# A change to a kernel

A Trainium2 kernel in Tile. Each change is traced through the code before it is run; then its result is given, and at the end why.

## The inputs

From the reference program:

~~~python
kernel_name = 'mk_conv_preact_d2_conv_nhwc192_2ff76a'
~~~

The reference program's inputs, by name, type and shape:

~~~text
x: float32 [4, 64, 64, 192]
L0_conv_in_proj_weight: float32 [768, 192]
L0_conv_out_proj_weight: float32 [192, 384]
L0_conv_x_proj_weight: float32 [4, 44, 384]
L0_conv_dt_projs_weight: float32 [4, 384, 12]
L0_conv_dt_projs_bias: float32 [4, 384]
L0_conv_A_logs: float32 [1536, 16]
L0_conv_Ds: float32 [1536]
L0_conv_out_norm_weight: float32 [384]
L0_conv_out_norm_bias: float32 [384]
L1_conv_W_in: float32 [192, 768]
L1_conv_conv_w: float32 [384, 1, 3, 3]
L1_conv_conv_b: float32 [384]
L1_conv_W_x: float32 [384, 44]
L1_conv_W_dt: float32 [12, 384]
L1_conv_b_dt: float32 [384]
L1_conv_A_log: float32 [384, 16]
L1_conv_D_param: float32 [384]
L1_conv_W_out: float32 [384, 192]
L1_conv_gamma: float32 [384]
L1_conv_beta: float32 [384]
~~~

## The kernel

This version passes the check below. Parts that the changes do not touch are left out, as marked.

~~~python
import math
from contextlib import ExitStack
import numpy as np
import concourse.bass as bass
import concourse.tile as tile
from concourse import mybir
from concourse._compat import with_exitstack
F32 = mybir.dt.float32
AF = mybir.ActivationFunctionType
ALU = mybir.AluOpType
NB, HW, CH = 4, 64, 192
L = HW * HW
DI, NS, DR, KD = 384, 16, 12, 4
ND = DI // 128
CB, NC2 = 96, 2
LC = 512
NCH = L // LC
NG = 2
NXD = DR + 2 * NS
NX = 64
NJ = LC // 128
SEG = 128
# ... lines 23 to 29 stand in the diff
W = NB * DI
SHIFT = 2.5
REACH = 118.0
def bc(ap, axis, n):
    ap = ap.unsqueeze(axis)
    shape = list(ap.shape)
    shape[axis] = n
    return ap.to_broadcast(shape)
class Layer:
    def __init__(self, tc, ctx, consts, second, w, scratch, alive=None):
# ... lines 40 to 42 left out
        self.ident, self.group, self.onesm, self.one = consts
        self.xg_dram, self.bc_pool = scratch
        self.n_xp = 1 if second else KD
        wp = ctx.enter_context(tc.tile_pool(name=f"w{second:d}", bufs=1))
        def load(name, shape):
            t = wp.tile(shape, F32, name=f"{name}_{second:d}")
            nc.sync.dma_start(t, w[name])
            return t
        self.w_xp = load("w_xp", [128, ND, self.n_xp, NXD])
        self.w_dt = load("w_dt", [DR, self.n_xp, DI])
# ... lines 53 to 77 left out
    def run(self, src, dst):
        tc = self.tc
        with tc.tile_pool(name="u", bufs=1) as pu:
            self.u = pu.tile([128, ND, L], F32, name="u")
            self.project(src)
            with tc.tile_pool(name="y", bufs=1) as py:
# ... lines 84 to 86 left out
    def project(self, src):
        nc, tc, second = self.tc.nc, self.tc, self.second
        with ExitStack() as ctx:
# ... lines 90 to 122 left out
            for t in range(NCH):
                for i in range(NC2):
                    part = xT[:, i, t * LC : (t + 1) * LC]
# ... lines 126 to 205 left out
                xd = pv.tile([NXD, LC], F32, name="xd")
# ... lines 207 to 210 left out
                e = pv.tile([128, ND, LC], F32, name="dtu")
                w = pv.tile([128, ND, LC], F32, name="cum", bufs=2 if second else 1)
# ... lines 213 to 242 left out
                        end = pv.tile([128, ND, 1], F32, name="end")
                        nc.vector.tensor_mul(end, last(cum, k), self.A_max.unsqueeze(2))
                        top = pv.tile([128, 1], F32, name="top")
# ... lines 246 to 259 left out
                yp = [ps_y.tile([128, LC], F32, name="yp") for _ in range(ND)]
# ... lines 261 to 370 left out
class Stage:
# ... lines 372 to 398 left out
        nc.scalar.activation(rs, rs, AF.Sqrt, bias=self.gn_eps[:CB])
# ... lines 400 to 423 left out
    def load_y(self, y, t, py, pl, pos):
# ... lines 425 to 436 left out
    def finish_steps(self, batches, sbuf, banks, pc):
        nc = self.tc.nc
        py, pz, pl, ps, pw = sbuf
# ... lines 440 to 443 left out
        def start(y):
            r = [[self.load_y(y, t, py, pl, pos)] for t in range(NCH)]
            for lo, hi in ((0, 2), (2, NCH)):
# ... lines 447 to 459 left out
                for t in range(lo, hi):
                    part = slice((t - lo) * NJ, (t - lo + 1) * NJ)
# ... lines 462 to 468 left out
        def gated(zg, yt, rs, off):
            for j in range(NJ):
                part = yt[:, j, :]
# ... lines 472 to 500 left out
        v = gated(zgs.pop(0), *ready[0][0])
        for i, (b, t) in enumerate(flat):
            if i + 2 < len(flat):
                b2, t2 = flat[i + 2]
                zgs.append(load_gate(batches[b2][3], t2))
# ... lines 506 to 508 left out
            if i + 1 < len(flat):
                b1, t1 = flat[i + 1]
                more = gated(zgs.pop(0), *ready[b1][t1])
            out(batches[b][0], batches[b][1], t, v)
            v = more
            yield True
class FirstLayer(Stage):
    def __init__(self, tc, ctx, consts, w, dram, good):
        nc = tc.nc
# ... lines 518 to 524 stand in the diff
            nc.sync.dma_start(t, w[name])
            return t
# ... lines 527 to 541 stand in the diff
        nc.vector.tensor_scalar_mul(self.tri, self.tri, a_col)
        self.dsum = wp.tile([128, DI], F32, name="dsum_f")
        with tc.tile_pool(name="d4", bufs=1) as pd:
            d4 = pd.tile([128, KD, DI], F32, name="d4")
            nc.sync.dma_start(d4, w["D_rows"].partition_broadcast(128))
            nc.vector.tensor_add(self.dsum, d4[:, 0, :], d4[:, 1, :])
            nc.vector.tensor_add(self.dsum, self.dsum, d4[:, 2, :])
            nc.vector.tensor_add(self.dsum, self.dsum, d4[:, 3, :])
            a_log = pd.tile([128, KD, ND, NS], F32, name="a_log")
            nc.sync.dma_start(a_log, w["A_log"])
            ref = pd.tile([128, KD], F32, name="a_ref")
            nc.sync.dma_start(ref, w["a_ref"].partition_broadcast(128))
            ln_n = pd.tile([128, NS], F32, name="ln_n")
            nc.sync.dma_start(ln_n, w["ln_n"].partition_broadcast(128))
            for k in range(KD):
                nc.vector.tensor_scalar(a_log[:, k], a_log[:, k], ref[:, k : k + 1], None, ALU.subtract)
            nc.vector.tensor_tensor(a_log, a_log, bc(bc(ln_n, 1, KD), 2, ND), ALU.subtract)
            nc.vector.tensor_mul(a_log, a_log, a_log)
            nc.vector.tensor_scalar(a_log, a_log, 1e-12, None, ALU.is_le)
            top = pd.tile([128, 1], F32, name="a_top")
            nc.vector.tensor_reduce(top, a_log.rearrange("p k d n -> p (k d n)"), mybir.AxisListType.X, ALU.min)
            nc.vector.tensor_tensor(self.good, self.good, top, ALU.min)
# ... lines 564 to 572 stand in the diff
        self.reach()
        self.finish([(src, dst, (self.y_row[:, b, :], self.y_col[:, b, :]), gates[b]) for b, (src, dst) in enumerate(zip(srcs, dsts))])
    def load_y(self, y, t, py, pl, pos):
        nc = self.tc.nc
        yt = py.tile([128, NJ, DI], F32, name="yt")
        nc.sync.dma_start(yt, pos(y[0], t))
        yc = pl.tile([128, NJ, DI], F32, name="yc")
        n = LC // HW
        v = y[1].rearrange("(w h) e -> h w e", h=HW)[t * n : (t + 1) * n].rearrange("(j s) w e -> s w j e", s=2)
        for s in range(2):
            nc.sync.dma_start(yc[s * HW : (s + 1) * HW], v[s])
        nc.gpsimd.tensor_tensor(yt, yt, yc, ALU.add)
        return yt
    def inspect(self, var, ps):
        nc = self.tc.nc
        n = var.shape[1]
        ok = ps.tile([128, n], F32, name=f"ok{n}")
        nc.vector.tensor_scalar(ok, var, 3.0e38, None, ALU.is_le)
        low = ps.tile([128, 1], F32, name="low")
        nc.vector.tensor_reduce(low, ok, mybir.AxisListType.X, ALU.min)
        nc.vector.tensor_tensor(self.good, self.good, low, ALU.min)
# ... lines 594 to 604 stand in the diff
        nc, tc = self.tc.nc, self.tc
        with ExitStack() as ctx:
            pool = lambda name, bufs, **k: ctx.enter_context(tc.tile_pool(name=name, bufs=bufs, **k))
            px, pl, ps, p2, p1 = pool("xT", 2), pool("ld", 3), pool("st", 2), pool("pp2", 2), pool("pp1", 1)
            pm = pool("pm", 3, space=bass.MemoryType.PSUM)
            pt = pool("pt", 2, space=bass.MemoryType.PSUM)
            pq = pool("pq", 2, space=bass.MemoryType.PSUM)
            pb = pool("pb", 1, space=bass.MemoryType.PSUM)
            rows = LC // HW
            def normed(src):
                self.xT = px.tile([CB, NC2, L], F32, name="xT")
                self.w_in = ps.tile([CB, NC2, 2 * DI], F32, name="w_in")
                self.bias = ps.tile([128, 2 * ND], F32, name="bias")
                self.norm(src, pl, ps, pt)
                return self.xT, self.w_in, self.bias
            ready = normed(srcs[0])
            for b, gate in enumerate(gates):
                xT, w_in, bias = ready
                xw = p1.tile([64, L], F32, name="xw")
# ... lines 624 to 626 left out
                for t in range(NCH):
                    if t == NCH // 2 and b + 1 < NB:
                        ready = normed(srcs[b + 1])
                    at = slice(t * LC, (t + 1) * LC)
# ... lines 631 to 637 left out
                    for j in range(NJ):
                        part = slice(j * 128, (j + 1) * 128)
# ... lines 640 to 644 left out
                        for e in range(ND):
                            nc.tensor.matmul(
                                bp[:, j, :], u[:, e, part], self.w_bc[:, e, :], start=(e == 0), stop=(e == ND - 1)
                            )
                    nc.sync.dma_start(spread(self.uT[:, b, :]), ut)
                    nc.sync.dma_start(spread(self.y_row[:, b, :]), du)
                    bt = p2.tile([128, NJ, 128], F32, name="bt")
                    nc.vector.tensor_copy(bt, bp)
                    nc.sync.dma_start(spread(self.bc[:, b, :]), bt)
# ... lines 654 to 656 left out
                    xh = p2.tile([32, LC], F32, name="xh")
                    nc.vector.tensor_copy(xh, xp[:32])
                    nc.sync.dma_start(self.xd[: 2 * DR, b, at], xh[: 2 * DR])
                    to = xw.rearrange("p (w h) -> p h w", h=HW)[32:, t * rows : (t + 1) * rows, :]
                    nc.vector.tensor_copy(to, xp[32:].rearrange("p (h w) -> p h w", w=HW))
                    zg = p2.tile([128, ND, LC], F32, name="zg")
                    for e in range(ND):
                        nc.scalar.activation(zg[:, e, :], in_proj(ND + e, t), AF.Identity, bias=bias[:, ND + e : ND + e + 1])
                    nc.sync.dma_start(gate[t], zg)
                nc.sync.dma_start(self.xd[2 * DR :, b, :], xw[32 : 32 + 2 * DR])
    def scans(self):
# ... lines 668 to 685 stand in the diff
            yold = p1.tile([128, W], F32, name="yold")
# ... lines 687 to 703 stand in the diff
                if k % 2 == 0:
                    return dram[lo : lo + n]
                return dram.rearrange("(h w) b e -> w h b e", w=HW)[lo // HW, lo % HW : lo % HW + n]
# ... lines 707 to 713 stand in the diff
                        at = k // 2 * HALF + k % 2 * (DR + 1)
                        of = xd_dram[i * DR : (i + 1) * DR, :, lo : lo + n]
                        row += k % 2 * RW
# ... lines 717 to 723 stand in the diff
                    for k in range(KD):
                        at = k * 2 * NS
                        for row, lo, n in runs(k, self.r, RW, k % 2 == 1):
                            nc.sync.dma_start(
                                self.b[top(k) + row : top(k) + row + n], place(bc_dram[:, :, at : at + NS], k, lo, n)
                            )
# ... lines 730 to 740 stand in the diff
                    for n, (w, t) in enumerate(terms):
                        for b in range(2):
                            nc.tensor.matmul(
                                self.m[half(b), :DI],
                                w(a, 2 * b + j),
                                t(a, 2 * b + j),
                                start=n == 0,
                                stop=n == len(terms) - 1,
                                skip_group_check=True,
                            )
                def v(self, i):
                    own = lambda a: slice(a * HALF, a * HALF + 2 * (DR + 1))
                    self.swap(i, [(lambda a, b: xd[own(a), b, :], lambda a, b: w_dt[own(a), :])])
                def parts(self, i):
                    if i == 0:
                        self.e = p1.tile([128, W], F32, name="e")
                        self.up = p1.tile([128, W], F32, name="up")
                    nc.scalar.activation(self.e[:, cols(i)], self.m[:, :DI], AF.Abs)
                    nc.scalar.activation(self.up[:, cols(i)], self.m[:, :DI], AF.Relu)
                def exp(self):
                    nc.scalar.activation(self.e, self.e, AF.Exp, scale=-1.0)
                def log(self):
                    self.l = p1.tile([128, W], F32, name="l")
                    nc.scalar.activation(self.l, self.e, AF.Ln, bias=one)
                def plus(self):
# ... lines 766 to 778 stand in the diff
                    nc.vector.tensor_mul(self.dtu[:, cols(i)], self.m[:, :DI], ut[:, cols(i)])
                def keep_dt(self, i):
                    if i == 0:
                        self.dt = p1.tile([128, W], F32, name="dt")
                    nc.scalar.copy(self.dt[:, cols(i)], self.m[:, :DI])
# ... lines 784 to 853 stand in the diff
            plan = {}
            for it in rounds:
                for at, engine, f in it.steps():
                    plan.setdefault((it.r * NS + at, engine), []).append(f)
# ... lines 858 to 954 stand in the diff
        self.name, self.width, self.whole = name, width, whole
        if dram is not None:
            shapes = {"dt": [128, ND, LC], "cum": [128, ND, LC], "dtuT": [128, NJ, DI], "bT": [128, NJ, NS]}
            shapes["rows"] = [NS, LC]
            self.dram = {n: dram.tile(shape, F32, name=f"{n}_{name}") for n, shape in shapes.items()}
    def shapes(self):
        nb = self.width // 128
        return {"dt": [128, ND, self.width], "cum": [128, ND, self.width], "dtuT": [128, nb, DI], "bT": [128, nb, NS]}
    def pieces(self, name, t):
        if self.whole is None:
            return [(t, self.dram[name])]
        of, n, r = self.whole.dram[name], self.width // KD, []
        if name in ("dt", "cum"):
            to = t.rearrange("p d (h k w) -> p d h k w", h=2, w=n)
            of = of.rearrange("p d (h k w) -> p d h k w", h=2, w=SEG)
            for d in range(ND):
                for h in range(2):
                    r.append((to[:, d, h], of[:, d, h, :, h * (SEG - n) : h * (SEG - n) + n]))
            return r
        for k in range(KD):
            block, at = divmod(k * n, 128)
# ... lines 976 to 978 left out
    def c_pieces(self, lo, hi, t):
# ... lines 980 to 982 left out
        to = t.rearrange("p (h n k w) -> p h n k w", h=2, n=hi - lo, k=2)
        of = self.whole.dram["rows"][lo:hi, :].rearrange("n (h k w) -> h k n w", h=2, w=SEG)
        at = lambda h: slice(h * (SEG - n), h * (SEG - n) + n)
# ... lines 986 to 991 left out
class SecondLayer(Stage):
    CLASSES = ((0, 1, 2 * SEG), (1, 4, SEG), (4, 8, SEG // 2), (8, 16, SEG // 4))
    def __init__(self, tc, ctx, consts, w, dram, alive):
        nc = tc.nc
        self.tc, self.w, self.alive, self.dram = tc, w, alive, dram
        self.ident, self.group, self.one = consts
        wp = ctx.enter_context(tc.tile_pool(name="ws", bufs=1))
        def load(name, shape):
            t = wp.tile(shape, F32, name=f"{name}_s")
            nc.sync.dma_start(t, w[name])
            return t
        self.w_xp = load("w_xq", [128, ND, 1, NX])
        self.w_dt = load("w_dtb", [DR + 1, 1, DI])
# ... lines 1005 to 1014 left out
        for i, (lo, hi, _) in enumerate(self.CLASSES):
# ... lines 1016 to 1027 left out
        for at in (0, SEG, 3 * SEG - 1, 4 * SEG - 1):
# ... lines 1029 to 1042 left out
    def project(self, batches):
        nc, tc = self.tc.nc, self.tc
        with ExitStack() as ctx:
# ... lines 1046 to 1052 left out
            half = NCH // 2
            def normed(src):
                self.xT = px.tile([CB, NC2, L], F32, name="xT")
                self.w_in = ps.tile([CB, NC2, 2 * DI], F32, name="w_in")
                self.bias = ps.tile([128, 2 * ND], F32, name="bias")
# ... lines 1058 to 1060 left out
            for b, (_, y, gate, uc_dram) in enumerate(batches):
                xT, w_in, bias = ready
# ... lines 1063 to 1081 left out
                        acc = pa.tile([128, nh, HW], F32, name="acc")
# ... lines 1083 to 1141 left out
                xd = p3.tile([NX, LC], F32, name="xd")
# ... lines 1143 to 1156 left out
                cum = p3.tile([128, ND, LC], F32, name="cum")
# ... lines 1158 to 1167 left out
            def test(cum, r):
                for i, (_, _, n) in enumerate(self.CLASSES):
                    if (n > SEG) != r:
                        continue
                    n -= SEG * r
                    end = p2.tile([128, ND, KD], F32, name="end")
                    v = cum.rearrange("p d (k w) -> p d k w", w=SEG)
                    for k, at in ((0, n - 1), (2, SEG - n)):
                        nc.vector.tensor_mul(end[:, :, k : k + 2], v[:, :, k : k + 2, at], bc(self.A_max[:, i], 2, 2))
                    top = p2.tile([128, 1], F32, name="top")
                    nc.vector.tensor_reduce(top, end.rearrange("p d o -> p (d o)"), mybir.AxisListType.X, ALU.max)
                    nc.vector.tensor_max(self.alive, self.alive, top)
# ... lines 1180 to 1211 left out
    def scans(self, batches, ys):
        nc, tc = self.tc.nc, self.tc
        with ExitStack() as ctx:
# ... lines 1215 to 1227 left out
            N, PER = len(flat), len(flat) // len(batches)
            def load(it):
                for name, shape in it.shapes().items():
                    t = p1.tile(shape, F32, name=f"{name}{it.name[0]}")
                    for to, of in it.pieces(name, t):
                        nc.sync.dma_start(to, of)
                    setattr(it, name, t)
            sg, xTs, xs, as_, hs, cs, ends = {}, {}, {}, {}, {}, {}, {}
            each = lambda states: [(i, n, HALF // len(states)) for i, n in enumerate(states)]
            def by_state(g, of, to, func, scale=1.0, bias=0.0):
# ... lines 1238 to 1250 left out
                A = self.A if scale == 1.0 else self.A_half
# ... lines 1252 to 1263 left out
            def decay(g):
                as_[g] = p4.tile([128, ND, LC], F32, name="a")
                by_state(g, flat[g][0].dt, as_[g], AF.Exp)
# ... lines 1267 to 1313 left out
            def add_y(g, b):
                it, states, _ = flat[g]
                w = it.width // KD
                for q in range(b * NJ, (b + 1) * NJ):
                    k, d = divmod(q, ND)
                    rows = slice(0, w) if k < 2 else slice(SEG - w, SEG)
                    for i in range(len(states)):
                        at = k // 2 * HALF + i * 2 * w + k % 2 * w
                        nc.tensor.matmul(
                            yp[b][rows, q % NJ * 128 : (q % NJ + 1) * 128],
                            hs[g][:, d, at : at + w],
                            ident,
                            start=False,
                            stop=g % PER == PER - 1 and i == len(states) - 1,
                            is_transpose=rows.start == 0,
                            skip_group_check=True,
                        )
# ... lines 1331 to 1341 left out
            def end_y(b):
                y = p1.tile([128, NJ, DI], F32, name="ytm")
                for i in range(ND):
                    to = y.rearrange("p j e -> p (j e)")[:, i * LC : (i + 1) * LC]
                    (nc.scalar.copy if i == 1 else nc.vector.tensor_copy)(to, yp[i])
                stores.extend(store(y, b, 0))
            stores = []
            def store(y, b, near):
                far = near + SEG
# ... lines 1351 to 1358 left out
            def store_next():
                to, of = stores.pop(0)
# ... lines 1361 to 1409 left out
def two_layer_vmamba(ctx: ExitStack, tc, x, out, ident, group, w0, w1):
    nc = tc.nc
    cp = ctx.enter_context(tc.tile_pool(name="const", bufs=1))
    dr = ctx.enter_context(tc.tile_pool(name="dram", bufs=1, space=bass.MemoryType.DRAM))
    bc_pool = ctx.enter_context(tc.tile_pool(name="rows", bufs=4, space=bass.MemoryType.DRAM))
    ident_t = cp.tile([128, 128], F32, name="ident")
    nc.sync.dma_start(ident_t, ident)
# ... lines 1417 to 1420 left out
    one = cp.tile([128, 1], F32, name="one")
    nc.vector.memset(one, 1.0)
    mid = [dr.tile([L, CH], F32, name=f"mid{b}") for b in range(NB)]
    gates = [dr.tile([NCH, 128, ND, LC], F32, name=f"gate{b}") for b in range(NB)]
    consts = (ident_t, group_t, onesm, one)
    ys = [dr.tile([L, DI], F32, name=f"y{b}") for b in range(NB)]
    good = cp.tile([128, 1], F32, name="good")
    nc.vector.memset(good, 1.0)
    with ExitStack() as c0:
        dram = (
            dr.tile([L, NB, DI], F32, name="uT"),
            dr.tile([L, NB, KD * 2 * NS], F32, name="bc"),
# ... lines 1433 to 1440 stand in the diff
        layer.run([x[b] for b in range(NB)], mid, gates)
    alive = cp.tile([128, 1], F32, name="alive")
    nc.vector.memset(alive, -3.0e38)
    with ExitStack() as c1:
        layer = SecondLayer(tc, c1, (ident_t, group_t, one), w1, dr, alive)
        layer.run([(mid[b], out[b], ys[b], gates[b]) for b in range(NB)])
    flags = cp.tile([1, 2], mybir.dt.int32, name="flags")
    with tc.tile_pool(name="alive", bufs=1, space=bass.MemoryType.PSUM) as pa:
        top = cp.tile([1, 2], F32, name="top_all")
        for i, t in enumerate((good, alive)):
            row = pa.tile([1, 128], F32, name=f"row{i}")
            nc.tensor.transpose(row, t, ident_t)
            nc.vector.tensor_reduce(top[:, i : i + 1], row, mybir.AxisListType.X, (ALU.min, ALU.max)[i])
        nc.vector.tensor_scalar(top[:, 0:1], top[:, 0:1], 0.5, None, ALU.is_lt)
        nc.vector.tensor_scalar(top[:, 1:2], top[:, 1:2], ALL_ZERO, None, ALU.is_gt)
        nc.vector.tensor_max(top[:, 1:2], top[:, 0:1], top[:, 1:2])
        nc.vector.tensor_copy(flags, top)
    bad, more = (
        nc.values_load(flags[:, i : i + 1], min_val=0, max_val=1, skip_runtime_bounds_check_because="it is 0 or 1")
# ... lines 1460 to 1471 left out
def _arrays(i):
    c = lambda a: np.ascontiguousarray(a)
    a = {name: np.asarray(v) for name, v in i.items()}
    order = list(range(DR)) + [DR + t * NS + n for n in range(NS) for t in range(2)]
# ... lines 1476 to 1505 left out
    at = {0: 0, 2: DR, 1: 32, 3: 32 + DR}
    xd = np.zeros((64, DI), np.float32)
    for k in range(KD):
        xd[at[k] : at[k] + DR] = x0[k, :DR]
    r["w0_w_xd"] = c(xd.reshape(64, ND, 128).transpose(2, 1, 0))
    r["w0_w_bc"] = c(x0[:, DR:].reshape(KD * 2 * NS, ND, 128).transpose(2, 1, 0))
    one = np.zeros((NX, 1), np.float32)
    one[DR] = 1
    rows = lambda k: k // 2 * HALF + k % 2 * (DR + 1)
    cols = lambda k: k // 2 * HALF + k % 2 * RW
    wd, grid = np.zeros((128, DI), np.float32), np.zeros((128, NB, HALF), np.float32)
    steps, which = np.zeros((128, 128), np.float32), np.zeros(128, int)
    for k in range(KD):
        wd[rows(k) : rows(k) + DR] = f("dt_projs_weight")[k].T
        wd[rows(k) + DR] = f("dt_projs_bias")[k]
        grid[rows(k) + DR, :, k % 2 * RW : k % 2 * RW + RW] = 1
# ... lines 1522 to 1535 stand in the diff
    states = np.arange(1, NS + 1)
    r["w0_ln_n"] = np.log(states).astype(np.float32)[None]
    r["w0_b_last"] = c(np.broadcast_to(np.exp(-SHIFT * states).astype(np.float32), (128, NB, NS)))
    xp = np.zeros((NX, DI), np.float32)
    x1 = s("W_x").T
    xp[:DR], xp[32:48], xp[48:] = x1[:DR], x1[DR : DR + NS], x1[DR + NS :]
    r["w1_w_xq"] = c(xp.reshape(1, NX, ND, 128).transpose(3, 2, 0, 1))
    r["w1_x_bias"] = one
    r["w1_w_dtb"] = c(np.concatenate([s("W_dt"), s("b_dt")[None]], axis=0)[:, None, :])
    r["w1_D_rows"] = c(s("D_param")[None])
    r["w0_D_rows"] = c(f("Ds").reshape(KD, DI))
# ... lines 1547 to 1564 left out
~~~

## The check

Each version is built for the chip and then run in the instruction-level simulator with its race detector on. The run must end, and the outputs must be finite and agree with the reference within bounds. A version can fail by a data race, a semaphore race, a deadlock, NaN or inf, wrong values, a read of memory that it has not written, or a refusal by the build. The simulator fills memory that was never written with NaN and refuses most reads of bytes that still belong to an earlier tile. Tile gives a tile its slot at its first write; tiles of one tag take their slots in the order in which the code first writes them, while other ready work may be reordered; a deadlock over slots is found when the kernel is built.

## Change 1, to the kernel above

~~~diff
--- before.py
+++ after.py
@@ -23,7 +23,7 @@
 LN_1E12 = math.log(1e12)
 GN_EPS = 1e-5
 ALL_ZERO = -105.0
-RW = 31
+RW = 30
 NR = -(-L // RW)
 HALF = 64
 ND2 = 2 * DI
@@ -518,7 +518,7 @@
         self.tc, self.w = tc, w
         self.ident, self.group, self.one = consts
         self.good = good
-        self.uT, self.bc, self.xd, self.y_row, self.y_col, self.tot, self.carry, self.zeros = dram
+        self.uT, self.bc, self.xd, self.y_row, self.y_col, self.carry, self.zeros = dram
         wp = ctx.enter_context(tc.tile_pool(name="wf", bufs=1))
         def load(name, shape):
             t = wp.tile(shape, F32, name=f"{name}_f")
@@ -527,15 +527,22 @@
         self.w_xd = load("w_xd", [128, ND, 64])
         self.w_bc = load("w_bc", [128, ND, KD * 2 * NS])
         self.w_dt = load("w_dtk", [128, DI])
-        self.mask = load("mask", [128, HALF])
+        self.masks = load("masks", [128, 2, HALF])
+        self.hold = load("hold", [128, NB, NS])
         self.gamma = load("gamma", [128, ND])
         self.beta = load("beta", [128, ND])
         self.ln_eps = wp.tile([128, 1], F32, name="ln_eps_f")
         nc.vector.memset(self.ln_eps, 1e-6)
         self.gn_eps = wp.tile([128, 1], F32, name="gn_eps_f")
         nc.vector.memset(self.gn_eps, GN_EPS)
-        self.shift = wp.tile([128, 1], F32, name="shift_f")
-        nc.vector.memset(self.shift, -SHIFT)
+        self.shift = {}
+        for by in (1.0, -1.0, -NS):
+            self.shift[by] = wp.tile([128, 1], F32, name=f"shift_{len(self.shift)}")
+            nc.vector.memset(self.shift[by], by * SHIFT)
+        self.minus = wp.tile([128, 128], F32, name="minus_f")
+        nc.vector.tensor_scalar_mul(self.minus, self.ident, -1.0)
+        self.far = wp.tile([128, 4 * W // 64], F32, name="far_f")
+        nc.vector.memset(self.far, -3.0e38)
         a_col = load("a_col", [128, 1])
         nc.scalar.activation(a_col, a_col, AF.Exp)
         self.tri = load("steps", [128, 128])
@@ -564,9 +571,10 @@
             z = pd.tile([128, W], F32, name="z")
             nc.vector.memset(z, 0.0)
             nc.sync.dma_start(self.zeros, z[:RW])
-            nc.sync.dma_start(self.y_col[L // 2 - 2 : L // 2 + 2], z[:4].rearrange("p (b e) -> p b e", b=NB))
-            for n in range(NS):
-                nc.sync.dma_start(self.carry[n].rearrange("c q r f -> (c q) (r f)"), z[:KD])
+            near = L // 2 // RW * RW
+            nc.sync.dma_start(self.y_col[near : L - near], z[: L - 2 * near].rearrange("p (b e) -> p b e", b=NB))
+            for t in self.carry:
+                nc.sync.dma_start(t, z[:, : 4 * W // 64])
     def run(self, srcs, dsts, gates):
         self.project(srcs, gates)
         self.scans()
@@ -594,11 +602,8 @@
     def reach(self):
         nc = self.tc.nc
         with self.tc.tile_pool(name="reach", bufs=1) as pool:
-            n = NR * KD * W // 128
-            t = pool.tile([128, n], F32, name="tot")
-            nc.sync.dma_start(t, self.tot.rearrange("(p f) -> p f", p=128))
             top = pool.tile([128, 1], F32, name="tot_top")
-            nc.vector.tensor_reduce(top, t, mybir.AxisListType.X, ALU.max)
+            nc.vector.tensor_reduce(top, self.far, mybir.AxisListType.X, ALU.max)
             nc.vector.tensor_scalar(top, top, REACH / NS - SHIFT, None, ALU.is_le)
             nc.vector.tensor_tensor(self.good, self.good, top, ALU.min)
     def project(self, srcs, gates):
@@ -668,18 +673,22 @@
         nc, tc = self.tc.nc, self.tc
         with ExitStack() as ctx:
             pool = lambda name, bufs, **k: ctx.enter_context(tc.tile_pool(name=name, bufs=bufs, **k))
-            p1, p2 = pool("b1", 1), pool("b2", 2)
-            p_x, p_e, p_t, p_b = pool("bx", 7), pool("be", 4), pool("bt", 4), pool("bb", 3)
-            ps_y = pool("psy", 1, space=bass.MemoryType.PSUM)
-            ps_q = pool("psq", 3, space=bass.MemoryType.PSUM)
-            ps_g = pool("psg", 1, space=bass.MemoryType.PSUM)
-            ident, mask, tri = self.ident, self.mask, self.tri
+            p1, p2, p3 = pool("b1", 1), pool("b2", 2), pool("b3", 3)
+            p_x, p_b = pool("bx", 7), pool("bb", 3)
+            ps_a = pool("psa", 1, space=bass.MemoryType.PSUM)
+            ps_f = pool("psf", 1, space=bass.MemoryType.PSUM)
+            ps_m = pool("psm", 3, space=bass.MemoryType.PSUM)
+            ident, minus, masks, tri = self.ident, self.minus, self.masks, self.tri
             N = NR * NS
+            SMALL = 4 * W // 64
             sets = lambda t: t.rearrange("p (b e) -> p b e", b=NB)
             cols = lambda i: slice(i * DI, (i + 1) * DI)
             wide = lambda i: slice(i * LC, (i + 1) * LC)
             half = lambda i: slice(i * HALF, (i + 1) * HALF)
             top = lambda k: k // 2 * HALF + k % 2 * RW
+            end = lambda t, c: t[c * HALF + 2 * RW : (c + 1) * HALF]
+            state = lambda s: NS - s % NS
+            accs = [ps_a.tile([128, LC], F32, name=f"acc{i}") for i in range(NB)]
             xd = p1.tile([128, NB, HALF], F32, name="xd")
             nc.sync.dma_start(xd, self.w["grid"])
             ut = p1.tile([128, W], F32, name="ut")
@@ -687,17 +696,21 @@
             nc.vector.memset(ut, 0.0)
             nc.vector.memset(yold, 0.0)
             b_in = [p1.tile([128, NB, NS], F32, name=f"b_in{i}") for i in range(2)]
-            c_in = [p1.tile([128, NB, NS], F32, name=f"c_in{i}") for i in range(2)]
-            for b, c in zip(b_in, c_in):
+            c_in = p1.tile([128, NB, NS], F32, name="c_in")
+            nc.vector.memset(c_in, 1.0)
+            for b in b_in:
                 nc.sync.dma_start(b, self.w["b_last"])
-                nc.vector.memset(c, 1.0)
             def block(k, r):
                 lo, hi = (r * RW, min(L, (r + 1) * RW)) if k < 2 else (max(0, L - (r + 1) * RW), L - r * RW)
                 return (0 if k < 2 else RW - (hi - lo)), lo, hi - lo
             def runs(k, r, most, turned=False):
                 row, lo, n = block(k, r)
                 while n:
-                    m = min(n, most, HW - lo % HW) if turned else min(n, most)
+                    m = min(n, most)
+                    if turned and m > HW - lo % HW:
+                        m = HW - lo % HW
+                    if turned and m < n:
+                        m = min(m, 16)
                     yield row, lo, m
                     row, lo, n = row + m, lo + m, n - m
             def place(dram, k, lo, n):
@@ -707,7 +720,7 @@
             class Round:
                 def __init__(self, r):
                     self.r = r
-                    self.b, self.c = b_in[r % 2], c_in[r % 2]
+                    self.b = b_in[r % 2]
                 def load_xd(self):
                     for i, k in enumerate((0, 2, 1, 3)):
                         row, lo, n = block(k, self.r)
@@ -717,7 +730,7 @@
                         nc.sync.dma_start(xd[at : at + DR, :, row : row + n], of)
                 def load_u(self):
                     for k in range(KD):
-                        for row, lo, n in runs(k, self.r, 16, k % 2 == 1):
+                        for row, lo, n in runs(k, self.r, RW, k % 2 == 1):
                             row += top(k)
                             nc.sync.dma_start(sets(ut)[row : row + n], place(uT, k, lo, n))
                 def load_bc(self):
@@ -730,11 +743,18 @@
                             for c in range(2):
                                 to = c * HALF + k % 2 * RW + row
                                 of = bc_dram[:, 2 * c : 2 * c + 2, at + NS : at + 2 * NS]
-                                nc.sync.dma_start(
-                                    self.c[to : to + n, k // 2 * 2 : k // 2 * 2 + 2], place(of, k, lo, n)
-                                )
+                                nc.sync.dma_start(c_in[to : to + n, k // 2 * 2 : k // 2 * 2 + 2], place(of, k, lo, n))
+                def invert(self):
+                    self.ci = p1.tile([128, NB, NS], F32, name="ci")
+                    nc.vector.reciprocal(self.ci, c_in)
+                def ratios(self):
+                    self.ratio = p2.tile([128, NB, NS], F32, name="ratio")
+                    nc.gpsimd.tensor_tensor(self.ratio, c_in, hold, ALU.mult)
+                    nc.gpsimd.tensor_tensor(
+                        self.ratio[:, :, 1:], self.ratio[:, :, 1:], self.ci[:, :, : NS - 1], ALU.mult
+                    )
                 def bank(self):
-                    self.m = ps_q.tile([128, LC], F32, name="m", tag="q")
+                    self.m = ps_m.tile([128, LC], F32, name="m")
                 def swap(self, i, terms):
                     self.bank()
                     a, j = divmod(i, 2)
@@ -766,13 +786,10 @@
                     self.d = p1.tile([128, W], F32, name="d")
                     nc.gpsimd.tensor_scalar(self.d, self.e, 1.0, 1.0, ALU.add, ALU.mult)
                     nc.gpsimd.tensor_scalar(self.d, self.d, -1.0, 1.0, ALU.add, ALU.mult)
-                def rest(self):
-                    nc.gpsimd.tensor_tensor(self.d, self.e, self.d, ALU.subtract)
-                def total(self):
-                    nc.gpsimd.tensor_tensor(self.l, self.l, self.d, ALU.add)
                 def delta(self, i):
-                    one = lambda a, b: ident[half(a), half(a)]
-                    self.swap(i, [(one, lambda a, b, t=t: t[half(a), cols(b)]) for t in (self.l, self.up)])
+                    terms = [(ident, self.e), (minus, self.d), (ident, self.l), (ident, self.up)]
+                    part = lambda t: (lambda a, b: t[half(a), cols(b)])
+                    self.swap(i, [(lambda a, b, w=w: w[half(a), half(a)], part(t)) for w, t in terms])
                 def times_u(self, i):
                     if i == 0:
                         self.dtu = p1.tile([128, W], F32, name="dtu")
@@ -784,70 +801,89 @@
                 def sums(self, i):
                     self.bank()
                     nc.tensor.matmul(self.m, tri, self.dt[:, wide(i)], start=True, stop=True)
-                def grow(self, i):
+                def fall(self, i):
                     if i == 0:
-                        self.g0 = ps_g.tile([128, LC], F32, name="g0")
-                        to = self.g0
+                        self.f0 = ps_f.tile([128, LC], F32, name="f0")
+                        to = self.f0
                     else:
                         if i == 1:
-                            self.g = p2.tile([128, W - LC], F32, name="g")
-                        to = self.g[:, wide(i - 1)]
-                    nc.scalar.activation(to, self.m, AF.Exp, bias=shift)
+                            self.f = p2.tile([128, W - LC], F32, name="f")
+                        to = self.f[:, wide(i - 1)]
+                    nc.scalar.activation(to, self.m, AF.Exp, bias=shift[1.0], scale=-1.0)
+                def first(self, i):
+                    if i == 1:
+                        self.g = p1.tile([128, W], F32, name="g")
+                    nc.scalar.activation(self.g[:, wide(i)], self.m, AF.Exp, bias=shift[-NS], scale=float(NS))
                 def sums_d(self, i):
                     self.swap(i, [(lambda a, b: tri[half(a), half(a)], lambda a, b: self.dt[half(a), cols(b)])])
                 def keep_sums(self, i):
                     if i == 0:
-                        self.cum = p2.tile([128, W], F32, name="cum")
-                    nc.scalar.activation(self.cum[:, cols(i)], self.m[:, :DI], AF.Identity, bias=shift)
+                        self.fd = p2.tile([128, W], F32, name="fd")
+                        self.cum = p1.tile([128, W], F32, name="cum")
+                    nc.scalar.activation(self.fd[:, cols(i)], self.m[:, :DI], AF.Exp, bias=shift[1.0], scale=-1.0)
+                    nc.scalar.activation(self.cum[:, cols(i)], self.m[:, :DI], AF.Identity, bias=shift[-1.0])
                 def keep_total(self):
-                    to = tot[self.r * KD * W : (self.r + 1) * KD * W]
+                    self.tot = p2.tile([128, SMALL], F32, name="tot")
                     for c in range(2):
-                        nc.sync.dma_start(to.rearrange("(c q f) -> c q f", c=2, q=2)[c], end(self.cum, c))
+                        narrow(self.tot, self.cum, c)
+                def test(self):
+                    nc.vector.tensor_tensor(far, far, self.tot, ALU.max)
                 def load_y(self):
                     r = self.r
-                    if r == MIDDLE:
-                        for k in (2, 3):
-                            nc.sync.dma_start(yold[top(k) : top(k) + RW], zeros)
                     for k in range(KD):
-                        if (k % 2 == 1 and r < MIDDLE) or (k > 1 and r == MIDDLE):
-                            continue
-                        for row, lo, n in runs(k, r, 16):
-                            row += top(k)
-                            nc.sync.dma_start(sets(yold)[row : row + n], (y_row, y_col)[k % 2][lo : lo + n])
-                def end_y(self, b):
-                    if b == 2:
+                        row, lo, n = block(k, r)
+                        for c in range(2):
+                            at = c * HALF + k % 2 * RW
+                            to = yold[at : at + RW, k // 2 * ND2 : (k // 2 + 1) * ND2]
+                            if k > 1 and r == MIDDLE:
+                                nc.sync.dma_start(to, zeros[:, :ND2])
+                            elif k % 2 == 0 or r >= MIDDLE:
+                                nc.sync.dma_start(
+                                    to[row : row + n].rearrange("p (j e) -> p j e", j=2),
+                                    (y_row, y_col)[k % 2][lo : lo + n, 2 * c : 2 * c + 2],
+                                )
+                def add_old(self, i):
+                    c_tiles = range(2)
+                    for c in c_tiles:
+                        nc.tensor.matmul(
+                            accs[i][half(c), :DI], ident[half(c), half(c)], yold[half(c), cols(i)],
+                            start=False, stop=True, skip_group_check=True,
+                        )
+                def end_y(self, i):
+                    if i == 0:
                         self.y = p1.tile([128, W], F32, name="yt")
-                    nc.vector.tensor_add(self.y[:, cols(b)], self.yp[b][:, :DI], yold[:, cols(b)])
+                    nc.scalar.copy(self.y[:, cols(i)], accs[i][:, :DI])
                 def store_y(self):
                     for k in range(KD):
-                        for row, lo, n in runs(k, self.r, 16):
-                            row += top(k)
-                            to, of = (y_row, y_col)[k % 2][lo : lo + n], sets(self.y)[row : row + n]
+                        row, lo, n = block(k, self.r)
+                        for c in range(2):
+                            at = c * HALF + k % 2 * RW + row
+                            of = self.y[at : at + n, k // 2 * ND2 : (k // 2 + 1) * ND2]
+                            of = of.rearrange("p (j e) -> p j e", j=2)
+                            to = (y_row, y_col)[k % 2][lo : lo + n, 2 * c : 2 * c + 2]
                             if k > 1 and self.r == MIDDLE:
                                 nc.gpsimd.dma_start(to, of, accum_op=ALU.add)
                             else:
                                 nc.sync.dma_start(to, of)
                 def steps(self):
                     s = lambda f, *a: (lambda: f(*a))
-                    r = [(-32, "sp", self.load_xd), (-20, "sp", self.load_u), (-8, "sp", self.load_bc)]
+                    r = [(-32, "sp", self.load_xd), (-20, "sp", self.load_u), (-9, "sp", self.load_bc)]
                     for i in range(NB):
                         r += [(i - 24, "pe", s(self.v, i)), (i - 23, "act", s(self.parts, i))]
-                        r += [(i - 14, "pe", s(self.delta, i)), (i - 13, "dve", s(self.times_u, i))]
-                        r += [(i - 13, "act", s(self.keep_dt, i))]
-                        r += [(i - 8, "pe", s(self.sums_d, i)), (i - 7, "act", s(self.keep_sums, i))]
+                        r += [(i - 16, "pe", s(self.delta, i)), (i - 15, "dve", s(self.times_u, i))]
+                        r += [(i - 15, "act", s(self.keep_dt, i))]
+                        r += [(i - 9, "pe", s(self.sums_d, i)), (i - 8, "act", s(self.keep_sums, i))]
                     r += [(-19, "act", self.exp), (-18, "act", self.log), (-18, "pool", self.plus)]
-                    r += [(-17, "pool", self.rest), (-16, "pool", self.total)]
-                    r += [(-10, "pe", s(self.sums, 1)), (-9, "act", s(self.grow, 1))]
-                    r += [(-9, "pe", s(self.sums, 2)), (-8, "act", s(self.grow, 2))]
-                    r += [(-7, "pe0", s(self.sums, 0)), (-7, "late", s(self.grow, 0))]
-                    r += [(-3, "sp", self.keep_total), (6, "sp", self.load_y), (NS + LAG + 1, "sp", self.store_y)]
-                    for i, b in enumerate((2, 0, 3, 1)):
-                        r += [(NS + LAG, f"dve{i}", s(self.end_y, b))]
+                    for i in (1, 2):
+                        r += [(i - 12, "pe0", s(self.sums, i)), (i - 11, "act", s(self.fall, i)), (i - 11, "act", s(self.first, i))]
+                    r += [(-9, "pe0", s(self.sums, 0)), (-8, "act", s(self.first, 0)), (-6, "late", s(self.fall, 0))]
+                    r += [(-4, "sp", self.keep_total), (-1, "dve", self.test)]
+                    r += [(-5, "dve", self.invert), (-4, "pool", self.ratios)]
+                    r += [(3, "sp", self.load_y), (NS, "sp", self.store_y)]
                     return r
-            w_dt, one, shift, zeros, tot = self.w_dt, self.one, self.shift, self.zeros, self.tot
+            w_dt, one, shift, zeros, hold, far = self.w_dt, self.one, self.shift, self.zeros, self.hold, self.far
             uT, bc_dram, xd_dram, y_row, y_col, carry = self.uT, self.bc, self.xd, self.y_row, self.y_col, self.carry
             MIDDLE = L // 2 // RW
-            LAG = 2
             AHEAD = 6
             LEAD = 33
             rounds = [Round(r) for r in range(NR)]
@@ -858,97 +894,107 @@
             def planned(s, engine):
                 for f in plan.get((s, engine), []):
                     f()
-            xs, es, bs, qs, ts = {}, {}, {}, {}, {}
-            of = lambda s: (rounds[s // NS], s % NS)
-            end = lambda t, c: t[c * HALF + 2 * RW : (c + 1) * HALF]
+            xs, bs, sxs, small, back = {}, {}, {}, {}, {}
+            of = lambda s: rounds[s // NS]
+            def narrow(to, t, c):
+                nc.sync.dma_start(
+                    to[half(c)].rearrange("(q k) f -> q k f", q=4), end(t, c).rearrange("q (k f) -> q k f", k=16)
+                )
             def carry_in(s):
+                n = state(s)
+                v = carry[(n - 1) // 2].rearrange("(c p q r k) f -> p r q c (k f)", c=2, p=2, q=2, r=2)
                 for r in range(2):
-                    to = end(xs[s], r).rearrange("q (c f) -> q c f", c=2)
-                    nc.sync.dma_start(to, carry[s % NS][:, :, r, :].rearrange("c q f -> q c f"))
+                    to = xs[s][r * HALF + 2 * RW : r * HALF + 2 * RW + 2].rearrange("q (c f) -> q c f", c=2)
+                    nc.sync.dma_start(to, v[n % 2, r])
+            def keep_end(s, i):
+                if i == 0:
+                    sxs[s] = p2.tile([128, W], F32, name="sx")
+                nc.scalar.copy(sxs[s][:, cols(i)], accs[i][:, :DI])
+            def shrink(s):
+                small[s] = p3.tile([128, SMALL], F32, name="small")
+                for c in range(2):
+                    narrow(small[s], sxs[s], c)
+            def decay(s):
+                back[s] = p3.tile([128, SMALL], F32, name="back")
+                nc.scalar.activation(back[s], of(s).tot, AF.Exp, scale=-float(state(s)))
+            def settle(s):
+                nc.gpsimd.tensor_tensor(back[s], back[s], small[s], ALU.mult)
             def carry_out(s):
-                for c in range(2):
-                    nc.sync.dma_start(carry[s % NS][c].rearrange("q r f -> q (r f)"), end(ts[s], c))
-            def decay(s):
-                it, n = of(s)
-                es[s] = p_e.tile([128, W], F32, name="es")
-                nc.scalar.activation(es[s], it.cum, AF.Exp, scale=-(n + 1.0))
+                nc.sync.dma_start(carry[(state(s) - 1) // 2], back[s])
             def b_mask(s, i):
-                it, n = of(s)
                 if s not in bs:
                     bs[s] = p_b.tile([128, NB, HALF], F32, name="b")
-                nc.scalar.mul(bs[s][:, i, :], mask, it.b[:, i, n : n + 1])
+                n = state(s)
+                nc.scalar.mul(bs[s][:, i, :], masks[:, n % 2, :], of(s).b[:, i, n - 1 : n])
             def grown(s, engine):
-                it, n = of(s)
+                it = of(s)
                 if s not in xs:
                     xs[s] = p_x.tile([128, W], F32, name="x")
+                if s % NS == 0:
+                    if engine is nc.gpsimd:
+                        engine.tensor_tensor(xs[s], it.dtu, it.g, ALU.mult)
+                    return
                 part = slice(0, LC) if engine is nc.vector else slice(LC, W)
-                x = it.dtu if n == 0 else xs[s - 1]
-                g = it.g0 if engine is nc.vector else it.g
-                engine.tensor_tensor(xs[s][:, part], x[:, part], g, ALU.mult)
-            def mix(s, r, j):
-                q = qs[s, r, j] = ps_q.tile([128, LC], F32, name="q", tag="q")
+                f = it.f0 if engine is nc.vector else it.f
+                engine.tensor_tensor(xs[s][:, part], xs[s - 1][:, part], f, ALU.mult)
+            def mix(s, i):
+                r, j = divmod(i, 2)
                 for c in range(2):
                     b = 2 * c + j
                     nc.tensor.matmul(
-                        q[half(c), :DI], bs[s][half(r), b, :], xs[s][half(r), cols(b)],
-                        start=True, stop=True, skip_group_check=True,
+                        accs[i][half(c), :DI], bs[s][half(r), b, :], xs[s][half(r), cols(b)],
+                        start=s % NS == 0, stop=state(s) == 1, skip_group_check=True,
                     )
-            def weigh(s, r, j):
-                it, n = of(s)
-                if s not in ts:
-                    ts[s] = p_t.tile([128, W], F32, name="t")
-                i = 2 * r + j
+            def weigh(s, i):
+                it, n = of(s), state(s)
+                part = accs[i][:, :DI]
                 nc.vector.scalar_tensor_tensor(
-                    ts[s][:, cols(i)], qs.pop((s, r, j))[:, :DI], it.c[:, i, n : n + 1], es[s][:, cols(i)], ALU.mult, ALU.mult
+                    part, part, it.ratio[:, i, n - 1 : n], it.fd[:, cols(i)], ALU.mult, ALU.mult
                 )
-            def add_y(s, c, j):
-                it, n = of(s)
-                if n == 0 and not hasattr(it, "yp"):
-                    it.yp = [ps_y.tile([128, LC], F32, name=f"yp{i}") for i in range(NB)]
-                for r in range(2):
-                    nc.tensor.matmul(
-                        it.yp[2 * c + j][half(r), :DI],
-                        ident[half(c), half(c)],
-                        ts[s][half(c), cols(2 * r + j)],
-                        start=n == 0,
-                        stop=n == NS - 1,
-                        skip_group_check=True,
-                    )
             engines = {e.engine for e in (nc.tensor, nc.scalar, nc.vector, nc.gpsimd, nc.sync)}
             with tc.manual_schedule(engines=engines):
                 tc.keep_in_program_order(nc.scalar.preload_act_table_set("natural_log_exp_and_others"))
-                for s in range(-LEAD, N + LAG + 3):
+                order = (0, 2, 1, 3)
+                for s in range(-LEAD, N + 6):
                     on = lambda q: 0 <= q < N
-                    if on(s - 1):
-                        carry_out(s - 1)
+                    pair = lambda q: on(q) and state(q) % 2 == 1
+                    if pair(s - 1):
+                        shrink(s - 1)
+                    if pair(s - 5):
+                        carry_out(s - 5)
                     if on(s + AHEAD - 2):
                         carry_in(s + AHEAD - 2)
                     planned(s, "sp")
+                    if pair(s):
+                        for i in order:
+                            keep_end(s, i)
+                    if pair(s - 2):
+                        decay(s - 2)
                     if on(s + 2):
-                        decay(s + 2)
                         for i in range(NB):
                             b_mask(s + 2, i)
                     planned(s, "act")
                     if on(s + AHEAD):
                         grown(s + AHEAD, nc.gpsimd)
+                    if pair(s - 4):
+                        settle(s - 4)
                     planned(s, "pool")
-                    for i in range(NB):
+                    for at, i in enumerate(order):
                         if on(s):
-                            weigh(s, i % 2, i // 2)
-                        planned(s, f"dve{i}")
-                        if i == 1:
+                            weigh(s, i)
+                        if at == 1:
                             planned(s, "dve")
                     if on(s + AHEAD):
                         grown(s + AHEAD, nc.vector)
-                    for i in range(NB):
-                        j, r = divmod(i, 2)
+                    planned(s, "late")
+                    for at, i in enumerate(order):
+                        if on(s) and state(s) == 1:
+                            of(s).add_old(i)
+                            of(s).end_y(i)
                         if on(s + 1):
-                            mix(s + 1, r, j)
-                        if on(s - LAG):
-                            add_y(s - LAG, 1 - r, j)
-                        if i == 1:
+                            mix(s + 1, i)
+                        if at == 1:
                             planned(s, "pe0")
-                            planned(s, "late")
                     planned(s, "pe")
 class Chunk:
     def __init__(self, name, width, dram=None, whole=None):
@@ -1433,8 +1479,7 @@
             dr.tile([KD * DR, NB, L], F32, name="xd"),
             dr.tile([L, NB, DI], F32, name="y_row"),
             dr.tile([L, NB, DI], F32, name="y_col"),
-            dr.tile([NR * KD * W], F32, name="tot"),
-            [dr.tile([2, 2, 2, ND2], F32, name=f"carry{n}") for n in range(NS)],
+            [dr.tile([128, 4 * W // 64], F32, name=f"carry{n}") for n in range(NS // 2)],
             dr.tile([RW, W], F32, name="zeros"),
         )
         layer = FirstLayer(tc, c0, (ident_t, group_t, one), w0, dram, good)
@@ -1522,14 +1567,19 @@
         own, last = slice(cols(k), cols(k) + RW), k // 2 * HALF + 2 * RW + k % 2
         tri = np.tri(RW, dtype=np.float32)
         steps[own, own] = tri.T if k < 2 else tri
-        steps[own, last] = 1
+        steps[own, last] = steps[own, last + 2] = 1
         which[own] = which[last] = k
-    mask = steps.copy()
+    masks, hold = np.zeros((128, 2, HALF), np.float32), np.ones((128, NB, NS), np.float32)
     for k in range(KD):
         last = k // 2 * HALF + 2 * RW + k % 2
-        mask[last, cols(k) : cols(k) + RW] = mask[last, last] = 1
+        own = slice(cols(k), cols(k) + RW)
+        for p in range(2):
+            masks[own, p, k % 2 * RW : k % 2 * RW + RW] = steps[own, own]
+            masks[last, p, k % 2 * RW : k % 2 * RW + RW] = 1
+            masks[own, p, 2 * RW + 2 * p + k % 2] = masks[last, p, 2 * RW + 2 * p + k % 2] = 1
+        hold[last] = hold[last + 2] = np.arange(NS) % 2
     r["w0_w_dtk"], r["w0_grid"], r["w0_steps"] = wd, grid, steps
-    r["w0_mask"] = c(np.concatenate([mask[:HALF, :HALF], mask[HALF:, HALF:]]))
+    r["w0_masks"], r["w0_hold"] = masks, hold
     a_log = f("A_logs").reshape(KD, DI, NS)
     r["w0_a_col"] = c(a_log[which, 0, 0][:, None])
     r["w0_a_ref"] = c(a_log[:, 0, 0][None])
~~~

### Trace

1. The diff, hunk by hunk.
- `RW` 31 to 30, so `NR` = 137 and rows 60..63 of each half are spare.
- `dram` loses `tot`. `carry` becomes 8 tiles `[128, 96]`.
- New `masks`, `hold`, `minus`, `far` and three `shift` tiles. `y_col` zeroing uses `near`.
- `reach` reduces `far`.
- `scans`: pools become psa 4 banks, psf 1, psm 3. `accs` are permanent, `c_in` is single, `runs` is reworked.
- `Round`: adds `invert`, `ratios`, `fall`, `first`, `test`, `add_old`. `delta` has four terms.
- The loop counts states 16 down to 1, with a shrunk carry through `narrow`.
- Host: builds `masks` and `hold`; `steps` gains column `last + 2`.

2. Edges with RW = 30. `MIDDLE` = 2048//30 = 68 and `near` = 2040, so 16 rows are zeroed from `z[:16]`. At r = 68, k = 1 loads y_col 2040..2069. Rows 2040..2055 are the zeroed ones, and 2056..2069 came from k = 3 in rounds below 68, whose lowest row is 4096 - 68·30 = 2056. For k = 3 at r = 68 the block is 2026..2055; its yold rows get `zeros[:, :ND2]` and its store is `accum_op=ALU.add`, issued after the k = 1 store. Round 136 has 16 rows. Every row is covered.

3. `runs`: with n = 30 and lo%64 = 40 the pieces are 24 cut to 16, then 8, then 6. With lo%64 = 50 they are 14 and 16. No piece crosses a 64 boundary, and they sum to 30.

4. Algebra of the reversed states. x16 = dtu·exp(16(S-2.5)) from `first`, and each later x is multiplied by `fall` = exp(2.5-S). After mix(n), `weigh` multiplies by `ratio[n-1]`·fd. `ratio[n-1]` is C_n/C_{n-1}, and C_1 for n = 1, so state n ends with C_n·exp(-n(S-2.5)). That is the wanted sum. A tiny C gives a large ratio that is cancelled next, so relative error stays small. An exact zero C would give inf; matmul outputs do not make that likely, and rows 60..63 hold 1.0 from the memset.

5. Carry rows. State 16 has n%2 = 0 and fills output row 60 or 61. `hold` at index 15 is 1, so it is multiplied by fd. State 15 fills row 62 or 63. `keep_end` at s = 1 runs after mix(15), issued in iteration 0, and before `weigh(1)`. `hold` at index 14 is 0, so all four rows are zero before state 14. `decay` is exp(-15·tot): row 62 gets exp(-15·cum), while row 60 already holds fd and becomes exp(-16·cum). `steps[own, last + 2] = 1` supplies the totals for rows 62 and 63.

6. Carry addressing. `narrow` puts row q, piece k at partition c·64 + q·16 + k. `carry_in` reads `(c p q r k)` with k = 8: p picks the pair row, r picks the 768-column half, and (k f) = 768. Output column r·768 + j·384 in half c is direction r, batch 2c+j. It goes to xs half r, column c·768 + j·384. The indices agree. n = 16 and n = 15 both use carry[7]; n = 2 and n = 1 use carry[0].

7. Is `to[half(c)].rearrange("(q k) f -> q k f", q=4)` a legal SBUF side? Its second dim steps one whole partition. The Trainium skill's DMA page warns that such a pattern builds, but that the chip takes the partition from dim 0 only and misplaces the data. On that reading partitions 1..15 of `tot` stay unwritten, and `test` reads them. The printed code does not show whether the simulator models this or reads the pattern flat, as rows of the tile. This stays open as the main risk.

8. PSUM bits. mix(s) at s%16 == 0 has start=True over its 64 partitions and sets the bits of columns 0..383. Vector writes leave bits alone, so later start=False mixes add onto the weighed data. The PSUM page says both. `add_old` adds yold after `weigh` of state 1, `end_y` copies, then mix(s+1) starts afresh. Rows 60..63 of yold stay zero. `weigh` has one PSUM tensor input and an fp32 output, which is legal.

9. Do psm's three slots deadlock? `sums(0)` at -9 is held until `fall(0)` "late" at -6. At -8 ACT reads sums_d0, then PE writes sums_d1 and the next round's v0: live are sums0, sd1, v0. At -7 ACT reads sd1 and v0, then PE writes sd2 and v1. At -6 ACT reads sd2 and v1, `fall(0)` frees its bank, then PE writes sd3 and v2. Never more than three are live. A strict ring would make v0 wait for `fall(0)`, which stands behind `parts` of v0 on ACT. Slots come from a pool of free ones, though, and sums_d0's slot is free by then.

10. `f0`, one bank: the old round's last vector read is at 16r-7, the new write is "late" at 16r-6, and the first read is at 16r-5. Closed with `fall(0)` at -6.

11. Other lifetimes.
- `g` is written -10..-8 and read by gpsimd at -6, before its next write at +6. `dtu` is read at -6 and rewritten at +1.
- `c_in` is loaded at -9, read at -5 and -4, reloaded at +7.
- `tot` lives from -4 to +17; its second successor comes at +28.
- `small` is written q+1 and read q+4, with a reuse at q+7. `back` is written q+2 and stored q+5, with a reuse at q+8.
- xs: six live of seven. At s%16 == 0 gpsimd writes the full width and the vector call returns.
- `yt` is first made by i = 0, which is first in `order`.

12. Carry timing: pair q = 16r+1 is stored at 16r+6, and its earliest load is at 16r+12. For q = 16r+15 the store is at 16r+20, and state 2 loads at 16r+26. The loop ends at N+5, so the store at N+4 and `store_y` at N are issued.

13. Unused xs rows 62 and 63: masks are zero there, and xs is dtu·g with ut zero, so finite. `-NS` is a valid key in `shift`; the three names differ. The be and bt pools' 48 KiB go; g, cum, fd, sx and small tiles add less.

14. `delta`: e - d is formed first in PSUM, then l and up are added. All four tiles are last read at -13; the next `parts` is at -7.

15. Weighing: the algebra, lifetimes, banks and DRAM rows close. The riskiest new access is the DMA in `narrow` into a tile split as `(q k)`. Its index arithmetic matches the reading in `carry_in`, `v[n % 2, r]`, when read flat. If it is modelled as on the chip, unwritten partitions of `tot` would be read first. The second risk is slot order in psm. The forecast is a pass.

Verdict before the run: it passes the check (chance of passing: 66 in 100).

### Result

The version read memory that it had not written, or went out of bounds.

~~~text
RuntimeError: Attempt to read data for psum tensor m_3558 (id: 476) accessed memory that's potentially conflicting with
  - m_3534 (line 757, id: 473)
~~~

## Trying a fix

The message says that a read of `m_3558` touches bytes still belonging to the older `m_3534`, which carries line 757. Both tiles come from `bank`, which rebinds `self.m`. The change runs `sums(0)` at -9 on "pe0", then `sums_d(0)` at -9 on "pe" rebinds `self.m`, having written only `[:DI]`. At -8 `first(0)` reads all 512 columns, so columns 384 to 511 are stale. `fall(0)` at -6 would read the tile of `sums_d(2)`. The first total therefore has to stay bound until both readers are issued. A separate name would suffice for that, but would hold a bank across `parts` of the next round. Moving the steps shortens this: `sums(0)` at -8, both readers at -7, `sums_d` from -7 on "pe", `keep_total` behind the last `keep_sums`.

~~~diff
--- before.py
+++ after.py
@@ -873,10 +873,10 @@
                         r += [(i - 16, "pe", s(self.delta, i)), (i - 15, "dve", s(self.times_u, i))]
                         r += [(i - 15, "act", s(self.keep_dt, i))]
-                        r += [(i - 9, "pe", s(self.sums_d, i)), (i - 8, "act", s(self.keep_sums, i))]
+                        r += [(i - 7, "pe", s(self.sums_d, i)), (i - 6, "act", s(self.keep_sums, i))]
                     r += [(-19, "act", self.exp), (-18, "act", self.log), (-18, "pool", self.plus)]
                     for i in (1, 2):
                         r += [(i - 12, "pe0", s(self.sums, i)), (i - 11, "act", s(self.fall, i)), (i - 11, "act", s(self.first, i))]
-                    r += [(-9, "pe0", s(self.sums, 0)), (-8, "act", s(self.first, 0)), (-6, "late", s(self.fall, 0))]
-                    r += [(-4, "sp", self.keep_total), (-1, "dve", self.test)]
+                    r += [(-8, "pe0", s(self.sums, 0)), (-7, "act", s(self.first, 0)), (-7, "late", s(self.fall, 0))]
+                    r += [(-2, "sp", self.keep_total), (-1, "dve", self.test)]
                     r += [(-5, "dve", self.invert), (-4, "pool", self.ratios)]
                     r += [(3, "sp", self.load_y), (NS, "sp", self.store_y)]
~~~

`first(0)` and `fall(0)` now read the bank of `sums(0)` before "pe" rebinds it. The last vector read of the old `f0` precedes "late" at -7, and `g` is complete before -6. At most two `m` tiles are live, against three slots. `cum` is finished at -3, copied at -2, and `tot` is tested at -1; `fd` is ready for 0. The partition split in `narrow` remains the main hidden risk, since the failed run likely stopped before it. Chance of passing: 70 in 100.

The patched version stopped with an error in the simulator.

~~~text
ValueError: tot_3632: access pattern [[1536, 4], [1, 1536]] at element offset 0, with 4-byte elements, spans bytes [0, 6144) of each partition, counted from the tensor's first byte there, but the tensor's bytes there are [0, 384). On trn2 a run past the end does not wrap into the next partition: it lands on whatever is allocated after the tensor in the same one. Keep the access inside the tensor, or allocate one tensor that covers the whole range
~~~

### A second try, on top of the first

The first fault is gone: no `m` tile is named any more, and another fault that it hid now shows, the open risk of step 7. The tensor `tot_3632` is the destination of `narrow`, called by `keep_total`. Splitting `to[half(c)]` as `(q k) f -> q k f` steps 16 partitions in dim 0 and one partition in dim 1. The message shows it as `[[1536, 4], [1, 1536]]`: 16 rows of 96 elements make 1536, or 6144 bytes, against the 384 a partition of `tot` holds. `shrink` sends `small` down the same path. The repair must give 64 partitions 96 elements each without partition steps in a later dim. A DRAM tile does it: four rows go in whole, 64 rows of 96 come out. The order `q`, `k`, `f` that `carry_in` expects stays.

~~~diff
--- before.py
+++ after.py
@@ -676,4 +676,5 @@
             p1, p2, p3 = pool("b1", 1), pool("b2", 2), pool("b3", 3)
             p_x, p_b = pool("bx", 7), pool("bb", 3)
+            p_n = pool("bn", 4, space=bass.MemoryType.DRAM)
             ps_a = pool("psa", 1, space=bass.MemoryType.PSUM)
             ps_f = pool("psf", 1, space=bass.MemoryType.PSUM)
@@ -898,7 +899,7 @@
             of = lambda s: rounds[s // NS]
             def narrow(to, t, c):
-                nc.sync.dma_start(
-                    to[half(c)].rearrange("(q k) f -> q k f", q=4), end(t, c).rearrange("q (k f) -> q k f", k=16)
-                )
+                packed = p_n.tile([4, W], F32, name="packed")
+                nc.sync.dma_start(packed, end(t, c))
+                nc.sync.dma_start(to[half(c)], packed.rearrange("q (k f) -> (q k) f", k=16))
             def carry_in(s):
                 n = state(s)
~~~

Each SBUF side now takes its partitions from dim 0 alone: four rows of `cum` or `sx` go out, 64 rows of `tot` or `small` come in, and only the DRAM side is reshaped. Both halves together fill 128 partitions. Tile orders the load after the store. The added waits on SP have iterations of slack. What weighs against it is values: this run stopped before the weighing, the carry and the final comparison. Chance of passing: 73 in 100.

The patched version passed the check.

The run confirms the patched version as a whole in the simulator; it was not run on a chip. The step move cures the rebinding, and the DRAM tile cures the split; the step move alone did not pass, and the DRAM tile was not run alone. Given up are one direct copy per half, now a store and a load on SP, and some distance between `keep_total` and `test`.

## Why change 1 failed

Two rules decide the case. A reader of `self.m` gets the bank bound last in program order, and Tile orders accesses to that tile without knowing which was meant; this is read from the code. Before the change `grow(0)` ran as "late" straight after "pe0" and ahead of "pe", so nothing rebound the name in between.

The second rule is on the Trainium skill's DMA page: an SBUF side takes its partitions from dim 0 only, and later steps run on inside that partition's row. The earlier kernel had no `narrow` and copied `end(...)` without splitting partitions.

A chip would be harmed by both (not run). It would exponentiate sums in the wrong layout plus leftover columns, and the copy would land past the end of `tot` and of `small`.

The trace in hindsight. Step 9 went wrong. It said "`fall(0)` frees its bank" and counted banks as if each reader kept its own tile, without checking which tile `self.m` names; the bank of `sums(0)` had no reader at all. Step 4 assumed that `first` and `fall` see the sums, and step 10 closed `f0` by timing without checking its source. Step 11's span of `g` is right as timing, but the write at -8 takes the wrong source. Step 15 repeated the error when it closed the banks, and its forecast of a pass was wrong.

Step 7's suspicion about `narrow` was sound and was left open. The run of the first try settled it: the simulator refuses the pattern instead of reading it flat. The first result had not tested it, because that run stopped at the other read. A warning found on the page and matched to a printed line deserved more weight than step 15 gave it. The patched version reshapes on the DRAM side only.

To carry over. When a change moves a producer or consumer that communicates through a shared attribute such as `self.m`, list every rebinding between the write and each read in program order, and compare the columns the bound tile had written with those read. Where a DMA's SBUF side splits its partitions over two dims, treat it as a fault, unless it is a destination walked through a DGE shape register, and reshape on the DRAM side or use separate DMAs.
